# A change to a kernel

A Trainium2 kernel in raw Bass. Each change is traced through the code before it is run; then its result is given, and at the end why.

## The inputs

From the reference program:

~~~python
kernel_name = 'mk_flamingo_gated_d1_seqx_r4_7100e9'
~~~

The reference program's inputs, by name, type and shape:

~~~text
x: float32 [32, 112, 256]
ctx_1024: float32 [32, 375, 256]
g_xattn: float32 [1]
g_ffn: float32 [1]
L0_xattn_wq: float32 [256, 256]
L0_xattn_bq: float32 [256]
L0_xattn_wk: float32 [256, 256]
L0_xattn_bk: float32 [256]
L0_xattn_wv: float32 [256, 256]
L0_xattn_bv: float32 [256]
L0_xattn_wo: float32 [256, 256]
L0_xattn_bo: float32 [256]
L0_ffn_router_w: float32 [256, 8]
L0_ffn_w1: float32 [256, 1024]
L0_ffn_b1: float32 [1024]
L0_ffn_w2: float32 [1024, 256]
L0_ffn_b2: float32 [256]
~~~

## The kernel

This version passes the check below. Parts that the changes do not touch are left out, as marked.

~~~python
from contextlib import ExitStack
import concourse.bass as bass
from concourse import mybir
F32 = mybir.dt.float32
F32R = mybir.dt.float32r
ALU = mybir.AluOpType
ACT = mybir.ActivationFunctionType
AX = mybir.AxisListType
NB, SQ, D = 32, 112, 256
SK = 375
SKP = SK + 1
NH, DH = 16, 16
NPAIR = NH // 2
FF, NE = 1024, 8
GB = 2
NG = NB // GB
TOK = GB * SQ
DC = D // 128
FC = FF // 128
KC, KN = 3, SK // 3
SCALE = float(DH) ** -0.5
EPS = 1e-5
LAG = 4
# ... lines 24 to 30 stand in the diff
    for word in text.split():
        word, _, late = word.replace("-", "+-").partition("+")
        name, _, i = word.partition(".")
        out.append((name, int(i or 0), int(late or 0)))
    return out
ORDER = [stages(text) for text in (
    """dn.0+2 s.11+1 st.4+1 s.12+1 st.5+1 wo+1 st.6+1 s.13+1 k.0 x2n+2 st.7+1 s.14+1 lo.0 st.8+1 ql+1 kl+1
# ... lines 38 to 40 left out
       s.14 cl+1 v.1 st.2 s.15 st.3 v.2 st.4 kl s.0-1 ct-1 st.5 s.1-1 q.0 s.2-1 st.6 st.7 q.1 s.3-1 n2 st.8
       ol+1 pv.0""",
# ... lines 43 to 64 stand in the diff
       q.0 q.1 s.0-1 pv.1 rw.7"""),
    (5, """mt st.8+1 s.1 k.1 s.2 st.9+1 s.3 st.10+1 dh.0+1 qs+1 st.11+1 s.4 pv.2+1 pv.3+1 l1-1 au+1 xb ks s.5
       s.6 v.0 n1 s.7 st.0 s.8 st.1 v.1 st.2 n2 st.3 s.9 s.10 ct"""),
    (32, """m s.11+1 st.4+1 wo+1 st.5+1 s.12+1 st.6+1 pv.0+1 pv.1+1 st.7+1 x2n+2 dn.0+2 x2t st.8+1 st.9+1 dh.1+2
       up.0 s.13+1 st.10+1 st.11+1 rt lo.0 s.14+1 rx s.15+1 up.1 dn.1+2 ol+1 mt pv.2+1 pv.3+1 up.2 rw.0 rw.1
       up.3 up.4 ol-1 lo.1 ol-3 lo.2 rw.2 up.5 au+1 up.6 st.0 st.1 n1 dh.0 st.2 rw.3 st.3 rw.4 lo.3 st.4
       st.5 n2 rw.5 st.6 pv.0 st.7 st.8 rw.6 pv.1 st.9 pv.2 st.10 rw.7 st.11 wo lo.4"""),
    (33, """au+1 lo.5+1 pv.3+1 lo.6+1 n1 lo.7+1 up.7+1 n2 wo x2n+1 dh.1+1 dn.0+1"""),
# ... lines 73 to 95 left out
BANKS = bank_plan()
# ... lines 97 to 100 left out
        self.ring = k % RING
        self.par = k % 2
        self.gpar = (k // GB) % 2
# ... lines 104 to 108 left out
    def count(self, per, off=0):
        return self.it * (8 * per) + self.k * per + off
    def group(self, per=1, off=0):
        return self.it * (8 // GB * per) + (self.k // GB) * per + off
def past(value):
    return not isinstance(value, int) or value > 0
def held(engine, passed, *waits):
    for s, v in waits:
        if past(v):
            engine.wait_ge(s, v)
            engine.sem_inc(passed, 1)
def build(nc, x, ctxT, g_xattn, g_ffn, wq, bq, wk, bk, wv, bv, wo, bo, wr, w1, b1, w2, b2, out):
    with ExitStack() as ctx:
        def sb(name, shape, dt=F32):
            return ctx.enter_context(nc.sbuf_tensor(name, shape, dt))
        def ps(name):
            return ctx.enter_context(nc.psum_tensor(name, [128, 512], F32))
        def sem(name):
            return ctx.enter_context(nc.semaphore(name))
        WQ = [sb("WQ_HI", [128, DC, D], F32R), sb("WQ_LO", [128, DC, D], F32R)]
        WK = [sb("WK_HI", [128, DC, D], F32R), sb("WK_LO", [128, DC, D], F32R)]
        WV = [sb("WV_HI", [128, DC, D], F32R), sb("WV_LO", [128, DC, D], F32R)]
        WO = sb("WO", [128, DC, D])
        WR = sb("WR", [128, DC, NE])
        WR2 = sb("WR2", [128, DC, 2, NE], F32R)
        W1 = [sb("W1_HI", [128, DC, FF], F32R), sb("W1_LO", [128, DC, FF], F32R)]
        W2 = [sb("W2_HI", [128, FC, D], F32R), sb("W2_LO", [128, FC, D], F32R)]
        BQ = sb("BQ", [128, DC])
        BK = sb("BK", [128, DC])
        B1 = sb("B1", [128, FC])
        BV = sb("BV", [KN, D])
        BO = sb("BO", [SQ, D])
        B2 = sb("B2", [SQ, D])
        GATE = sb("GATE", [128, 2])
        TG = sb("TG", [128, 2])
        IDENT = sb("IDENT", [128, 128])
        MHALF = sb("MHALF", [SQ, GB])
        X = sb("X", [SQ, 4, GB, D])
        CTRAW = sb("CTRAW", [128, DC, SK])
        CT = [sb("CT_HI", [128, 2, DC, SKP], F32R), sb("CT_LO", [128, 2, DC, SKP], F32R)]
# ... lines 149 to 151 left out
        RSTD1 = sb("RSTD1", [SQ, GB])
        XN = sb("XN", [SQ, GB, D])
# ... lines 154 to 162 stand in the diff
        MHI = sb("MHI", [NH, SQ], F32R)
        MLO = sb("MLO", [NH, SQ], F32R)
# ... lines 165 to 174 left out
        HG = sb("HG", [128, HR, TOK])
# ... lines 176 to 180 left out
        ZR = sb("ZR", [SQ, 4, GB])
        PR = sb("PR", [SQ, GB, 2])
# ... lines 183 to 190 stand in the diff
        OT = ps("OT")
        TR = ps("TR")
        sp_passed = sem("sp_passed")
        dve_passed = sem("dve_passed")
        pool_passed = sem("pool_passed")
# ... lines 196 to 209 stand in the diff
        x_loaded = [sem("x_loaded0"), sem("x_loaded1")]
# ... lines 211 to 218 stand in the diff
        ident_done = sem("ident_done")
        stats1_done = sem("stats1_done")
# ... lines 221 to 231 left out
        qs_loaded = sem("qs_loaded")
        k_ready = sem("k_ready")
        khi_done = sem("khi_done")
        klo_done = sem("klo_done")
        ks_loaded = [sem("ks_loaded0"), sem("ks_loaded1")]
        khi_moved = [sem(f"khi_moved{k}") for k in range(DIRECT)]
        klo_moved = [sem(f"klo_moved{k}") for k in range(DIRECT)]
# ... lines 239 to 249 left out
        m_loaded = sem("m_loaded")
# ... lines 251 to 274 left out
        lg_done = sem("lg_done")
# ... lines 276 to 285 left out
        dn_ready = sem("dn_ready")
        y_done = sem("y_done")
# ... lines 288 to 312 stand in the diff
                step(At(0, k))
        @block.sync
# ... lines 315 to 391 stand in the diff
                        sp.dma_start(CTRAW[:, :, :], src).then_inc(ct_loaded, 16)
# ... lines 393 to 403 stand in the diff
                        held(sp, sp_passed, (x1_done, b.group(GB, -GB)), (xn_done, b.group(GB, GB)))
# ... lines 405 to 426 stand in the diff
                pool.tensor_tensor(res[:, :], ve[:, :], MHALF[:, :], ALU.pow).then_inc(res_sem, 1)
                latest[0] = (res_sem, n)
            def step(now):
# ... lines 430 to 440 stand in the diff
                        held(pool, pool_passed, (k_ready, last.count(2, 2)), (v_ready, last.count(3, 3)), (ct_loaded, n3.count(16, 16)))
                        pool.tensor_copy(CT[0][:, n3.par, :, 0:SK], CTRAW[:, :, :]).then_inc(ct_hi_done, 1)
# ... lines 443 to 451 left out
                    if op == "lo" and pg.exists:
# ... lines 453 to 456 left out
                        pool.wait_ge(hthi_done, pg.group(FC, i + 1))
                        pool.tensor_tensor(HT[1][:, i, :], HG[:, i % HR, :], HT[0][:, i, :].bitcast(F32),
                                           ALU.subtract).then_inc(htlo_done, 1)
# ... lines 460 to 465 stand in the diff
                        rstd(MV2[:, lg.gpar], VE2, RSTD2, ve2_done, rstd2_done, lg.group(1, 1))
                    if op == "rw" and i == 7 and pg.exists:
# ... lines 468 to 474 left out
                    if op == "xb" and b.shift(1).exists:
                        nxt = b.shift(1)
# ... lines 477 to 482 left out
        def _(act):
            def step(now):
                for stage in now.order:
# ... lines 486 to 488 left out
                    ng, pg = b.shift(GB), b.shift(-LAG)
                    bank = P_BANK[BANKS.get((now.k, stage), 0)]
                    if op in SPLIT:
# ... lines 492 to 504 stand in the diff
                        act.activation(CT[0][:, 0, :, 0:SK], CTRAW[:, :, :], ACT.Copy).then_inc(ct_hi_done, 1)
                    if op == "tg":
                        act.wait_ge(proj_loaded, 16 * N_PROJ)
# ... lines 508 to 513 left out
                    if op == "k" and nn.exists:
                        if nn.k == 0:
                            act.wait_ge(bias_loaded, 32)
                        act.wait_ge(k_ready, nn.count(2, i + 1))
                        if 0 < nn.k <= DIRECT:
# ... lines 519 to 525 stand in the diff
                        if pg.exists:
                            act.wait_ge(lg_ready, pg.group(1, 1))
                        act.activation(XT[0][:, :, :], TURNED, ACT.Copy).then_inc(xthi_done, 1)
                    if op == "q" and ng.exists:
# ... lines 530 to 534 left out
                        act.activation(QHI[:, i, :], bank[:, 0:TOK], ACT.Identity,
                                       bias=BQ[:, i:i + 1]).then_inc(qhi_done, 1)
# ... lines 537 to 543 stand in the diff
                            act.wait_ge(pv_done, prv.count(4, pp - 3))
# ... lines 545 to 560 left out
                    if op == "up" and pg.exists:
                        act.wait_ge(up_ready, pg.group(FC, i + 1))
# ... lines 563 to 569 stand in the diff
                    if op == "rx" and pg.exists:
                        act.wait_ge(diff_done, pg.group(1, 1))
                        act.activation(ER[:, :, :], DIFF[:, :, :], ACT.Exp).then_inc(er_done, 1)
# ... lines 573 to 588 stand in the diff
                    b = now.shift(-late)
# ... lines 590 to 605 stand in the diff
                                          CT[0][:, 0, :, 0:SK].bitcast(F32), ALU.subtract).then_inc(ct_lo_done, 1)
# ... lines 607 to 614 left out
                    if op == "mt" and prv.exists:
# ... lines 616 to 618 left out
                        dve.tensor_tensor(MLO[:, :], TR[0:NH, 0:SQ], MHI[:, :].bitcast(F32),
                                          ALU.subtract).then_inc(mlo_done, 1)
                    if op == "s" and b.exists:
# ... lines 622 to 628 stand in the diff
                            dve.wait_ge(bias_loaded, 32)
                        dve.wait_ge(khi_done, nn.count(2, i + 1))
                        if 0 < nn.k <= DIRECT:
# ... lines 632 to 638 stand in the diff
                        if ng.k == 0:
                            dve.wait_ge(bias_loaded, 32)
# ... lines 641 to 701 left out
                    if op == "rt" and pg.exists:
                        dve.wait_ge(lg_ready, pg.group(1, 1))
# ... lines 704 to 710 stand in the diff
                        dve.tensor_tensor(DIFF[:, :, :], SORTED[:, :, :], SORTED[:, :, 0:1].to_broadcast([SQ, GB, NE]),
                                          ALU.subtract).then_inc(diff_done, 1)
# ... lines 713 to 744 left out
                    if op == "dn" and pg.exists:
# ... lines 746 to 749 left out
                        dve.scalar_tensor_tensor(out=y, in0=bank[0:SQ, 0:D], scalar=WT[:, i:i + 1],
                                                 in1=y, op0=ALU.mult, op1=ALU.add).then_inc(y_done, 1)
# ... lines 752 to 759 stand in the diff
                    pe.wait_ge(s, n)
                last[bank] = [(read_sem, value)]
# ... lines 762 to 767 left out
            def step(now):
                for stage in now.order:
# ... lines 770 to 772 left out
                    ng, pg = b.shift(GB), b.shift(-LAG)
                    p = BANKS.get((now.k, stage), 0)
                    if op == "mt" and prv.exists:
                        take("TR", mlo_done, prv.count(1, 1))
                        pe.wait_ge(max_done, prv.count(16, 16))
                        pe.transpose(TR[0:NH, 0:SQ], NEGM[:, prv.par, :], IDENT[0:SQ, 0:SQ]).then_inc(mt_ready, 1)
# ... lines 779 to 786 stand in the diff
                            else:
                                pe.wait_ge(ks_loaded[b.par], loads_of(b))
# ... lines 789 to 795 stand in the diff
                        if i == 0:
# ... lines 797 to 801 left out
                        for r in range(2):
# ... lines 803 to 822 stand in the diff
                        take("TR", an_done, pp2.count(1, 1))
# ... lines 824 to 845 left out
                    if op == "k" and nn.exists:
# ... lines 847 to 852 stand in the diff
                              lambda part, c: CT[part][:, nn.par, c, :]).then_inc(k_ready, 1)
                    if op == "v" and nn.exists:
# ... lines 855 to 859 left out
                        exact(P_BANK[p][0:KN, 0:D], lambda part, c: CT[part][:, nn.par, c, i * KN:(i + 1) * KN],
# ... lines 861 to 866 stand in the diff
                                mm = pe.transpose(TR[:, c * TOK + t * SQ:c * TOK + (t + 1) * SQ],
# ... lines 868 to 876 left out
                    if op == "x2t" and pg.exists:
                        take("TR", x2tlo_done, pg.group(1, 1))
                        pe.wait_ge(x2n_done, pg.group(GB, GB))
                        for c in range(DC):
                            for t in range(GB):
                                mm = pe.transpose(TR[:, c * TOK + t * SQ:c * TOK + (t + 1) * SQ],
                                                  XN[:, t, c * 128:(c + 1) * 128], IDENT[0:SQ, 0:SQ])
# ... lines 884 to 896 stand in the diff
                            for n, (kc, part) in enumerate((kc, part) for kc in range(DC) for part in XT):
# ... lines 898 to 901 left out
                        mm.then_inc(lg_ready, 1)
# ... lines 903 to 912 stand in the diff
                                   range(0, FC // 2) if op == "dh" else range(FC // 2, FC), last=FC - 1)
# ... lines 914 to 952 left out
~~~

## The check

Each version is built for the chip and then run in the instruction-level simulator with its race detector on. The run must end, and the outputs must be finite and agree with the reference within bounds. A version can fail by a data race, a semaphore race, a deadlock, NaN or inf, wrong values, a read of memory that it has not written, or a refusal by the build. The simulator fills memory that was never written with NaN and refuses most reads of bytes that still belong to an earlier tile.

## Change 1, to the kernel above

~~~diff
--- before.py
+++ after.py
@@ -24,7 +24,7 @@
 RING = 4
 VW = DH + 1
 HR = 3
-W2_PART = 2
+W_PART = 512
 DIRECT = 2
 def stages(text):
     out = []
@@ -43,22 +43,22 @@
     """mt s.4 st.9+1 wo+1 rw.6+1 st.10+1 qs+1 s.5 st.11+1 rw.7+1 s.6 k.0 k.1 m pv.1+1 pv.2+1 pv.3+1 au+1 s.7
        st.0 s.8 v.0 s.9 xb st.1 n1 v.1 st.2 dh.0+1 n2 cl+1 s.10 ks l1-1 st.3""")]
 SPECIAL = {k: stages(text) for k, text in (
-    (-3, """"""),
-    (-2, """cl+1 xl-2 l1 xn cx ct wk k.0 wv k.1 wq xt ka.2 l1-2 kd.1 q.0 q.1 qs v.0 cl v.1 xn-2 tg v.2 v.0-1
-       v.1-1 kd.0 ct-1"""),
+    (-3, """zh zi ld.0 ld.1 ld.2 ld.3 ld.4 ld.5 ld.6 ld.7 zp"""),
+    (-2, """cl+1 xl-2 l1 zr zq zv zy zo xn cx ct wk k.0 wv k.1 wq xt ka.2 l1-2 kd.0 q.0 q.1 qs v.0 cl v.1 xn-2 tg
+       v.2 v.0-1 v.1-1 ka.1 ct-1 lw.0"""),
     (-1, """k.0 k.1 xt-1 v.2"""),
-    (0, """s.0 s.1 s.2 s.3 s.4 ql+1 kd.1+1 s.5 kd.0+1 s.6 s.7 ka.2+1 s.8 lw2.0 s.9 s.10 s.11 lw1 q.0 on+1 s.12
-       s.13 ct q.1 s.14 s.15 k.0"""),
-    (1, """mt k.1+1 v.0+1 cl+2 s.0 s.1 w2.0 qs+1 s.2 m s.3 w1 st.0 ks+1 s.4 s.5 st.1 cl+1 kl+1 k.0 k.1 s.6 st.2
-       s.7 st.3 v.1+1 st.4 s.8 s.9 ql st.5 st.6 ks l1-1 on+1 ct st.7 s.10 pv.0 s.11 xn-1 st.8 st.9 pv.1
-       st.10 lw2.1 s.12 v.2+1 s.13 s.14 st.11 v.0 pv.2 s.15 v.1 s.0-1 s.1-1"""),
-    (2, """mt v.2+1 s.2 s.3 au+1 m pv.3+1 s.4 s.5 s.6 kl+1 k.0 st.0 s.7 cl+1 s.8 st.1 w2.1 k.1 s.9 ct st.2 s.10
-       v.0 st.3 v.1 n1 lw2.2 pv.0 st.4 s.11 v.2 s.12 st.5 s.13 xt st.6 st.7 xl s.14 st.8 ks wl m-1 st.9 n2
-       s.15 q.0 on+1 pv.1 s.0-1 cl bo s.1-1 xb+3 w2.2 lw2.3 pv.2 qs"""),
-    (3, """mt s.2 q.1+1 k.0 st.10+1 s.3 st.11+1 k.1 ks s.4 pv.3+1 s.5 v.0 kl+1 au+1 s.6 st.0 st.1 s.7 ql on+1 n1
-       wr st.2 st.3 s.8 st.4 wo+1 s.9 n2 m-1 s.10 st.5 wo ct w2.3 x2n+1 st.6 s.11 cl s.12 ks-1 pv.0 pv.1
-       st.7 st.8 k.0-1 pv.2 x2t-1 s.13 st.9 s.14 lo.0-1 st.10 k.1-1 st.11 s.15 up.0-1 pv.3 rt-1 lo.1-1
-       up.1-1"""),
+    (0, """s.0 w.0 lw.1 s.1 s.2 s.3 s.4 ql+1 kd.0+1 s.5 kd.1+1 s.6 s.7 ka.2+1 s.8 s.9 s.10 s.11 q.0 on+1 s.12
+       s.13 ct q.1 s.14 s.15 cl+1 w.1 lw.2 k.0"""),
+    (1, """mt k.1+1 v.0+1 w.2 s.0 s.1 qs+1 s.2 m s.3 st.0 ks+1 s.4 s.5 st.1 cl+1 kl+1 k.0 k.1 s.6 st.2 s.7 st.3
+       v.1+1 st.4 s.8 s.9 ql st.5 st.6 ks l1-1 on+1 ct st.7 s.10 pv.0 s.11 xn-1 st.8 st.9 pv.1 st.10 s.12
+       v.2+1 s.13 s.14 st.11 v.0 pv.2 s.15 v.1 s.0-1 s.1-1 lw.3"""),
+    (2, """mt v.2+1 w.3 s.2 s.3 au+1 m pv.3+1 s.4 s.5 s.6 kl+1 k.0 st.0 s.7 cl+1 s.8 st.1 k.1 s.9 ct st.2 s.10
+       lw.4 v.0 st.3 v.1 n1 pv.0 st.4 s.11 v.2 s.12 st.5 s.13 xt st.6 st.7 xl s.14 st.8 ks wl m-1 st.9 n2
+       s.15 q.0 on+1 pv.1 s.0-1 cl bo s.1-1 xb+3 pv.2 qs w.4 lw.5"""),
+    (3, """mt w.5 s.2 q.1+1 k.0 st.10+1 s.3 st.11+1 k.1 ks s.4 pv.3+1 s.5 lw.6 v.0 kl+1 au+1 s.6 st.0 st.1 s.7
+       ql on+1 n1 wr st.2 st.3 w.6 lw.7 s.8 st.4 wo+1 s.9 n2 m-1 s.10 st.5 wo ct x2n+1 st.6 s.11 cl s.12
+       ks-1 pv.0 pv.1 st.7 st.8 k.0-1 pv.2 w.7 x2t-1 s.13 st.9 s.14 lo.0-1 st.10 k.1-1 st.11 s.15 up.0-1
+       pv.3 rt-1 lo.1-1 up.1-1"""),
     (4, """mt up.2 up.3 au+1 xl lo.2 l1 up.4 up.5 xn v.1+1 s.0 s.1 xb+3 xb+1 st.0 kl+1 v.2+1 lo.3 st.1 s.2 st.2
        s.3 v.0 s.4 lo.4 st.3 rx kl s.5 st.4 n1 s.6 cl rw.0 up.6 s.7 rw.1 up.7 ct s.8 rw.2 lo.5 n2 s.9 v.1
        m-1 st.5 rw.3 s.10 s.11 lo.6 xt v.2 s.12 s.13 k.0-1 rw.4 rw.5 st.6 wo pv.0 rw.6 s.14 st.7 lo.7 s.15
@@ -154,9 +154,9 @@
         XT = [sb("XT_HI", [128, DC, TOK], F32R), sb("XT_LO", [128, DC, TOK], F32R)]
         QHI = sb("QHI", [128, DC, TOK], F32R)
         QLO = sb("QLO", [128, DC, TOK], F32R)
-        QS = sb("QS", [128, NH, RING * SQ], F32R)
-        KHI = sb("KHI", [128, DC, SK], F32R)
-        KLO = sb("KLO", [128, DC, SK], F32R)
+        QS = sb("QS", [128, 2, 2, NPAIR, TOK], F32R)
+        KHI = sb("KHI", [128, DC, SKP], F32R)
+        KLO = sb("KLO", [128, DC, SKP], F32R)
         KS = sb("KS", [128, RING, NPAIR, SKP], F32R)
         VA = sb("VA", [KN, RING, KC, NH, VW])
         NEGM = sb("NEGM", [SQ, 2, NH])
@@ -183,8 +183,8 @@
         WN = sb("WN", [SQ, GB, 2])
         WS = sb("WS", [SQ, GB])
         WT = sb("WT", [SQ, GB])
-        KD = nc.dram_tensor("k_parts", (2, 2, NPAIR, 32, SK), F32, kind="Internal").ap()
-        QD = nc.dram_tensor("q_parts", (2, 2, DC, 4, DH, TOK), F32, kind="Internal").ap()
+        KD = nc.dram_tensor("k_parts", (2, 2, 32, NPAIR * SKP), F32, kind="Internal").ap()
+        QD = nc.dram_tensor("q_parts", (2, 2, DH, NPAIR * TOK), F32, kind="Internal").ap()
         S_BANK = [ps("S0"), ps("S1")]
         T_BANK = [ps("T0"), ps("T1")]
         P_BANK = [ps("P0"), ps("P1")]
@@ -196,14 +196,12 @@
         wk_loaded = sem("wk_loaded")
         wv_loaded = sem("wv_loaded")
         wq_loaded = sem("wq_loaded")
-        w1_loaded = sem("w1_loaded")
-        w2_loaded = sem("w2_loaded")
+        w_loaded = sem("w_loaded")
         wk_split = sem("wk_split")
         wv_split = sem("wv_split")
         wq_split = sem("wq_split")
-        w1_split = sem("w1_split")
         wr_split = sem("wr_split")
-        w2_split = sem("w2_split")
+        w_split = sem("w_split")
         bias_loaded = sem("bias_loaded")
         proj_loaded = sem("proj_loaded")
         rest_loaded = sem("rest_loaded")
@@ -211,8 +209,13 @@
         ct_loaded = sem("ct_loaded")
         ct_hi_done = sem("ct_hi_done")
         ct_lo_done = sem("ct_lo_done")
-        pool_zeroed = sem("pool_zeroed")
-        dve_zeroed = sem("dve_zeroed")
+        pads_zeroed = sem("pads_zeroed")
+        qs_low_zeroed = sem("qs_low_zeroed")
+        qs_high_zeroed = sem("qs_high_zeroed")
+        qs_next_zeroed = sem("qs_next_zeroed")
+        ot_zeroed = sem("ot_zeroed")
+        va_ones_done = sem("va_ones_done")
+        mhalf_done = sem("mhalf_done")
         ones_done = sem("ones_done")
         tanh_done = sem("tanh_done")
         bo_done = sem("bo_done")
@@ -288,25 +291,34 @@
         out_stored = sem("out_stored")
         QS_LOADS = 3 * 2
         N_PROJ = 1 + 2
-        N_REST = 1 + 2 + 2
+        N_REST = 1 + 2 + 1 + 4
         TURNED = TR[:, 0:DC * TOK].rearrange("p (c n) -> p c n", c=DC)
         B2W = XN[:, 0, :]
         PT = PROBS[:, :].rearrange("p (k n) -> p k n", k=KC)
         def raw(first, chunks, width):
             return PROBS[:, first:first + chunks * width].rearrange("p (c n) -> p c n", c=chunks)
-        W1_IN, WK_IN, WV_IN, WQ_IN = raw(0, DC, FF), raw(DC * FF, DC, D), raw(DC * (FF + D), DC, D), raw(DC * (FF + 2 * D), DC, D)
-        W2_IN = HG[:, :, :].rearrange("p r n -> p (r n)")[:, 0:W2_PART * D].rearrange("p (c n) -> p c n", c=W2_PART)
-        def w2_part(i):
-            return slice(W2_PART * i, min(W2_PART * (i + 1), FC))
+        THIRD = NH * SQ
+        WK_IN, WV_IN, WQ_IN = raw(0, DC, D), raw(THIRD, DC, D), raw(2 * THIRD, DC, D)
+        W_IN = HG[:, :, :].rearrange("p r n -> p (r n)")[:, 0:W_PART]
+        def w_part(i):
+            if i < 4:
+                c, n = i % 2, slice(W_PART * (i // 2), W_PART * (i // 2 + 1))
+                return w1[c * 128:(c + 1) * 128, n], W_IN, W1[0][:, c, n], W1[1][:, c, n]
+            c = slice(2 * (i - 4), 2 * (i - 3))
+            return (w2[c.start * 128:c.stop * 128].rearrange("(c p) n -> p c n", p=128),
+                    W_IN.rearrange("p (c n) -> p c n", c=2), W2[0][:, c, :], W2[1][:, c, :])
         def loads_of(b):
-            return 48 * ((b.k - DIRECT) // 2 + 1)
+            return 32 * ((b.k - DIRECT) // 2 + 1)
+        def head(h):
+            return 2 * NPAIR // DC * (h // 2 % DC) + 2 * (h // 2 // DC) + h % 2
         def move_k(engine, b, row):
-            part, moved = (KLO, klo_moved) if row == 1 else (KHI, khi_moved)
+            part, moved = (KLO, klo_moved) if row == 0 else (KHI, khi_moved)
             for p in range(4):
-                engine.dma_start(KS[32 * row:32 * row + 32, b.ring, p:NPAIR:4, 0:SK].bitcast(F32),
+                engine.dma_start(KS[32 * row:32 * row + 32, b.ring, DC * p:DC * (p + 1), :].bitcast(F32),
                                  part[32 * p:32 * p + 32, :, :].bitcast(F32)).then_inc(moved[b.k], 16)
         SPLIT = {"wk": (WK_IN, WK, wk_loaded, wk_split), "wq": (WQ_IN, WQ, wq_loaded, wq_split),
-                 "wv": (WV_IN, WV, wv_loaded, wv_split), "w1": (W1_IN, W1, w1_loaded, w1_split)}
+                 "wv": (WV_IN, WV, wv_loaded, wv_split)}
+        LOW_ON_DVE = ("wk", "wq")
         block = ctx.enter_context(nc.Block())
         def run(engine, step):
             for k in range(FIRST, LAST + 1):
@@ -315,77 +327,88 @@
         def _(sp):
             def load(dst, src, loaded):
                 sp.dma_start(dst, src).then_inc(loaded, 16)
-            load(X[:, 0, :, :], x[0:GB].rearrange("j q d -> q j d"), x_loaded[0])
-            load(WQ_IN, wq.rearrange("(c p) n -> p c n", p=128), wq_loaded)
-            load(CTRAW[:, :, :], ctxT[0].rearrange("p (c n) -> p c n", c=DC), ct_loaded)
-            load(WK_IN, wk.rearrange("(c p) n -> p c n", p=128), wk_loaded)
-            load(BQ[:, :], bq, bias_loaded)
-            load(BK[:, :], bk, bias_loaded)
-            load(WV_IN, wv.rearrange("(c p) n -> p c n", p=128), wv_loaded)
-            load(BV[:, :], bv.partition_broadcast(KN), proj_loaded)
-            for i, src in enumerate((g_xattn, g_ffn)):
-                load(GATE[:, i:i + 1], src.partition_broadcast(128), proj_loaded)
-            load(X[:, 1, :, :], x[GB:2 * GB].rearrange("j q d -> q j d"), x_loaded[1])
             def at(first, n):
                 return slice(first, first + n) if isinstance(first, int) else bass.ds(sp.snap(first), n)
             def stack_q(g):
-                cols = slice(GB * g.gpar * SQ, GB * (g.gpar + 1) * SQ)
                 for row, part in ((0, 0), (1, 0), (2, 1)):
                     for hh in range(2):
                         r0 = 32 * row + DH * hh
-                        sp.dma_start(QS[r0:r0 + DH, hh:NH:2, cols].bitcast(F32),
-                                     QD[part, hh].rearrange("c p r n -> r (c p) n")).then_inc(qs_loaded, 16)
+                        sp.dma_start(QS[r0:r0 + DH, g.gpar, hh, :, :].bitcast(F32),
+                                     QD[part, hh].rearrange("r (g n) -> r g n", g=NPAIR)).then_inc(qs_loaded, 16)
             def step(now):
                 for op, i, late in now.order:
                     b = now.shift(-late)
                     nxt, nn, n4 = b.shift(1), b.shift(2), b.shift(4)
                     prv, ng, pg = b.shift(-1), b.shift(GB), b.shift(-LAG)
-                    if op == "lw1":
-                        load(W1_IN, w1.rearrange("(c p) n -> p c n", p=128), w1_loaded)
-                    if op == "lw2":
-                        part = w2_part(i)
+                    if op == "ld":
+                        if i == 0:
+                            load(X[:, 0, :, :], x[0:GB].rearrange("j q d -> q j d"), x_loaded[0])
+                        if i == 1:
+                            load(WQ_IN, wq.rearrange("(c p) n -> p c n", p=128), wq_loaded)
+                        if i == 2:
+                            load(CTRAW[:, :, :], ctxT[0].rearrange("p (c n) -> p c n", c=DC), ct_loaded)
+                        if i == 3:
+                            load(WK_IN, wk.rearrange("(c p) n -> p c n", p=128), wk_loaded)
+                        if i == 4:
+                            load(BQ[:, :], bq, bias_loaded)
+                            load(BK[:, :], bk, bias_loaded)
+                        if i == 5:
+                            load(WV_IN, wv.rearrange("(c p) n -> p c n", p=128), wv_loaded)
+                        if i == 6:
+                            load(BV[:, :], bv.partition_broadcast(KN), proj_loaded)
+                            for col, src in enumerate((g_xattn, g_ffn)):
+                                load(GATE[:, col:col + 1], src.partition_broadcast(128), proj_loaded)
+                        if i == 7:
+                            load(X[:, 1, :, :], x[GB:2 * GB].rearrange("j q d -> q j d"), x_loaded[1])
+                    if op == "lw":
+                        src, raw_in, _, _ = w_part(i)
                         if i:
-                            sp.wait_ge(w2_split, 2 * i)
-                        load(W2_IN[:, 0:part.stop - part.start, :],
-                             w2[part.start * 128:part.stop * 128].rearrange("(c p) n -> p c n", p=128), w2_loaded)
+                            sp.wait_ge(w_split, 2 * i)
+                        load(raw_in, src, w_loaded)
                     if op == "wl":
                         load(B1[:, :], b1, rest_loaded)
                         load(BO[:, :], bo.partition_broadcast(SQ), rest_loaded)
                         load(B2[:, :], b2.partition_broadcast(SQ), rest_loaded)
-                        for dst, src in ((WO, wo), (WR, wr)):
-                            load(dst[:, :, :], src.rearrange("(c p) n -> p c n", p=128), rest_loaded)
+                        load(WR[:, :, :], wr.rearrange("(c p) n -> p c n", p=128), rest_loaded)
+                        for i in range(2):
+                            for c in range(DC):
+                                load(WO[64 * i + 32 * c:64 * i + 32 * c + 32, :, :],
+                                     wo[128 * c + 32 * i:128 * c + 32 * i + 96].rearrange("(k r) n -> r k n", r=32)[:, 0:3:2, :],
+                                     rest_loaded)
                     if op == "m" and prv.exists:
-                        cols = slice(prv.ring * SQ, (prv.ring + 1) * SQ)
+                        cols = slice(prv.j * SQ, (prv.j + 1) * SQ)
                         held(sp, sp_passed, (mhi_done, prv.count(1, 1)))
-                        sp.dma_start(QS[96:97, :, cols].bitcast(F32), MHI[:, :].bitcast(F32)).then_inc(m_loaded, 16)
+                        sp.dma_start(QS[96:97, prv.gpar, :, :, cols].bitcast(F32), MHI[:, :].bitcast(F32)).then_inc(m_loaded, 16)
                         held(sp, sp_passed, (mlo_done, prv.count(1, 1)))
-                        sp.dma_start(QS[97:98, :, cols].bitcast(F32), MLO[:, :].bitcast(F32)).then_inc(m_loaded, 16)
+                        sp.dma_start(QS[97:98, prv.gpar, :, :, cols].bitcast(F32), MLO[:, :].bitcast(F32)).then_inc(m_loaded, 16)
                     if op == "ql" and nxt.exists:
                         held(sp, sp_passed, (qhi_stored, nxt.group(32, 32)), (qlo_stored, nxt.group(32, 32)),
                              (st_ready, b.group(12 * GB)))
                         if b.k == -1:
-                            sp.wait_ge(pool_zeroed, 3)
-                            sp.wait_ge(dve_zeroed, 5)
+                            sp.wait_ge(qs_low_zeroed, 1)
+                            sp.wait_ge(qs_high_zeroed, 1)
+                        if nxt.k == GB:
+                            sp.wait_ge(qs_next_zeroed, 1)
                         stack_q(nxt)
                     if op == "kd":
-                        held(sp, sp_passed, (klo_done if i == 1 else khi_done, nn.count(2, 2)))
+                        held(sp, sp_passed, (klo_done if i == 0 else khi_done, nn.count(2, 2)))
                         move_k(sp, nn, i)
                     if op == "ks" and nn.exists:
-                        held(sp, sp_passed, (ks_loaded[nn.par], loads_of(nn) - 48), (khi_done, nn.count(2, 2)))
-                        sp.dma_start(KD[nn.par, 0].rearrange("(c p) r n -> (p r) c n", c=DC),
+                        held(sp, sp_passed, (ks_loaded[nn.par], loads_of(nn) - 32), (khi_done, nn.count(2, 2)))
+                        sp.dma_start(KD[nn.par, 0].rearrange("r (p n) -> p r n", p=4),
                                      KHI[:, :, :].bitcast(F32)).then_inc(khi_stored, 16)
                         held(sp, sp_passed, (klo_done, nn.count(2, 2)))
-                        sp.dma_start(KD[nn.par, 1].rearrange("(c p) r n -> (p r) c n", c=DC),
+                        sp.dma_start(KD[nn.par, 1].rearrange("r (p n) -> p r n", p=4),
                                      KLO[:, :, :].bitcast(F32)).then_inc(klo_stored, 16)
                     if op == "kl" and nn.exists:
                         stored = nn.count(16, 16 - 16 * DIRECT)
                         held(sp, sp_passed, (st_ready, nn.count(12, -36)), (khi_stored, stored))
-                        for row in (0, 2):
-                            sp.dma_start(KS[32 * row:32 * row + 32, nn.ring, :, 0:SK].bitcast(F32),
-                                         KD[nn.par, 0].rearrange("g r n -> r g n")).then_inc(ks_loaded[nn.par], 16)
+                        sp.dma_start(KS[32:96, nn.ring, :, :].rearrange("p g n -> p (g n)").bitcast(F32),
+                                     KD[nn.par, 0].unsqueeze(0).to_broadcast([2, 32, NPAIR * SKP])
+                                     ).then_inc(ks_loaded[nn.par], 16)
                         held(sp, sp_passed, (klo_stored, stored))
-                        sp.dma_start(KS[32:64, nn.ring, :, 0:SK].bitcast(F32),
-                                     KD[nn.par, 1].rearrange("g r n -> r g n")).then_inc(ks_loaded[nn.par], 16)
+                        sp.dma_start(KS[0:32, nn.ring, :, :].rearrange("p g n -> p (g n)").bitcast(F32),
+                                     KD[nn.par, 1]).then_inc(ks_loaded[nn.par], 16)
                     if op == "cl" and n4.exists:
                         src = ctxT[n4.k:n4.k + 1].rearrange("o p (c n) -> (o p) c n", c=DC)
                         held(sp, sp_passed, (ct_lo_done, n4.count(1)))
@@ -393,11 +416,11 @@
                     if op == "qs" and ng.exists:
                         held(sp, sp_passed, (qs_loaded, ng.group(QS_LOADS * 16)), (qhi_done, ng.group(DC, DC)))
                         for hh in range(2):
-                            sp.dma_start(QD[0, hh].rearrange("c p r n -> (p r) c n"),
+                            sp.dma_start(QD[0, hh].rearrange("r (p n) -> p r n", p=4),
                                          QHI[64 * hh:64 * hh + 64, :, :].bitcast(F32)).then_inc(qhi_stored, 16)
                         held(sp, sp_passed, (qlo_done, ng.group(DC, DC)))
                         for hh in range(2):
-                            sp.dma_start(QD[1, hh].rearrange("c p r n -> (p r) c n"),
+                            sp.dma_start(QD[1, hh].rearrange("r (p n) -> p r n", p=4),
                                          QLO[64 * hh:64 * hh + 64, :, :].bitcast(F32)).then_inc(qlo_stored, 16)
                     if op == "xl" and b.exists and b.shift(2 * GB).exists:
                         src = x[at(b.group(GB, 2 * GB), GB)].rearrange("j q d -> q j d")
@@ -405,22 +428,13 @@
                         sp.dma_start(X[:, b.shift(2 * GB).gquad, :, :], src).then_inc(x_loaded[b.gpar], 16)
                     if op == "ol" and pg.exists:
                         dst = out[at(pg.group(GB), GB)].rearrange("j q d -> q j d")
-                        held(sp, sp_passed, (y_done, pg.group(GB, 2 * GB)))
+                        held(sp, sp_passed, (y_done, pg.group(GB, GB)))
                         sp.dma_start(dst, X1[:, pg.gpar, :, :]).then_inc(out_stored, 16)
             run(sp, step)
             sp.wait_ge(out_stored, 16 * NG)
         @block.gpsimd
         def _(pool):
-            pool.memset(MHALF[:, :], -0.5).then_inc(pool_zeroed, 1)
-            pool.memset(VA[:, :, :, :, DH:VW], 1.0).then_inc(pool_zeroed, 1)
-            pool.memset(QS[:, 0:NH // 2, :].bitcast(F32), 0.0).then_inc(pool_zeroed, 1)
-            pool.memset(IDENT[:, :], 0.0).then_inc(ident_done, 1)
-            pool.wait_ge(ident_done, 1)
-            pool.affine_select(out=IDENT[:, :], in_=IDENT[:, :], compare_op=ALU.not_equal, fill=1.0,
-                               base=0, pattern=[[-1, 128]], channel_multiplier=1).then_inc(ident_done, 1)
-            pool.wait_ge(pool_zeroed, 3)
-            pool.wait_ge(dve_zeroed, 3)
-            latest = [(dve_zeroed, 3)]
+            latest = [(ident_done, 2)]
             def rstd(mv, ve, res, ve_sem, res_sem, n):
                 pool.tensor_scalar(ve[:, :], mv[:, :, 1], EPS, None, ALU.add).then_inc(ve_sem, 1)
                 pool.wait_ge(ve_sem, n)
@@ -430,11 +444,39 @@
                 for op, i, late in now.order:
                     b = now.shift(-late)
                     ng, lg, pg = b.shift(GB), b.shift(-GB), b.shift(-LAG)
+                    if op == "zh":
+                        pool.memset(MHALF[:, :], -0.5).then_inc(mhalf_done, 1)
+                    if op == "zi":
+                        pool.memset(IDENT[:, :], 0.0).then_inc(ident_done, 1)
+                        pool.wait_ge(ident_done, 1)
+                        pool.affine_select(out=IDENT[:, :], in_=IDENT[:, :], compare_op=ALU.not_equal, fill=1.0,
+                                           base=0, pattern=[[-1, 128]], channel_multiplier=1).then_inc(ident_done, 1)
+                    if op == "zr":
+                        pool.memset(QS[:, 0, 0, :, :].bitcast(F32), 0.0).then_inc(qs_low_zeroed, 1)
+                        latest[0] = (qs_low_zeroed, 1)
+                    if op == "zy":
+                        pool.memset(QS[:, 1, :, :, :].bitcast(F32), 0.0).then_inc(qs_next_zeroed, 1)
+                        latest[0] = (qs_next_zeroed, 1)
+                    if op == "zv":
+                        pool.memset(VA[:, :, :, :, DH:VW], 1.0).then_inc(va_ones_done, 1)
+                        latest[0] = (va_ones_done, 1)
+                    if op in SPLIT and op not in LOW_ON_DVE:
+                        raw_in, parts, _, split = SPLIT[op]
+                        pool.wait_ge(split, 1)
+                        pool.tensor_tensor(parts[1][:, :, :], raw_in, parts[0][:, :, :].bitcast(F32),
+                                           ALU.subtract).then_inc(split, 1)
+                        latest[0] = (split, 2)
+                    if op == "w":
+                        _, raw_in, high, low = w_part(i)
+                        pool.wait_ge(w_split, 2 * i + 1)
+                        pool.tensor_tensor(low, raw_in, high.bitcast(F32), ALU.subtract).then_inc(w_split, 1)
+                        latest[0] = (w_split, 2 * i + 2)
                     if op == "bo":
                         pool.wait_ge(tanh_done, 1)
                         pool.wait_ge(rest_loaded, 16 * N_REST)
                         pool.tensor_scalar(BO[:, :], BO[:, :], TG[0:SQ, 0:1], None, ALU.mult).then_inc(bo_done, 1)
                         pool.wait_ge(bo_done, 1)
+                        latest[0] = (bo_done, 1)
                     if op == "ct" and b.shift(3).exists:
                         n3 = b.shift(3)
                         last = n3.shift(-2)
@@ -460,6 +502,8 @@
                         latest[0] = (htlo_done, pg.group(FC, i + 1))
                     if op == "l1" and ng.exists:
                         held(pool, pool_passed, (mv1_done, ng.group(GB, GB)))
+                        if ng.k == 0:
+                            pool.wait_ge(mhalf_done, 1)
                         rstd(MV1[:, :], VE1, RSTD1, ve1_done, rstd1_done, ng.group(1, 1))
                     if op == "x2n" and lg.exists:
                         held(pool, pool_passed, (mv2_done, lg.group(GB, GB)))
@@ -492,13 +536,12 @@
                         raw_in, parts, loaded, split = SPLIT[op]
                         act.wait_ge(loaded, 16)
                         act.activation(parts[0][:, :, :], raw_in, ACT.Copy).then_inc(split, 1)
-                    if op == "w2":
-                        part = w2_part(i)
-                        act.wait_ge(w2_loaded, 16 * (i + 1))
-                        act.activation(W2[0][:, part, :], W2_IN[:, 0:part.stop - part.start, :],
-                                       ACT.Copy).then_inc(w2_split, 1)
+                    if op == "w":
+                        _, raw_in, high, _ = w_part(i)
+                        act.wait_ge(w_loaded, 16 * (i + 1))
+                        act.activation(high, raw_in, ACT.Copy).then_inc(w_split, 1)
                     if op == "ka":
-                        act.wait_ge(klo_done if i == 1 else khi_done, nn.count(2, 2))
+                        act.wait_ge(klo_done if i == 0 else khi_done, nn.count(2, 2))
                         move_k(act, nn, i)
                     if op == "cx":
                         act.wait_ge(ct_loaded, 16)
@@ -519,7 +562,7 @@
                             act.wait_ge(khi_moved[nn.k - 1], 2 * 4 * 16)
                         elif nn.k > DIRECT:
                             act.wait_ge(khi_stored, nn.count(16, -16 * DIRECT))
-                        act.activation(KHI[:, i, :], bank[:, 0:SK], ACT.Identity,
+                        act.activation(KHI[:, i, :], bank[:, 0:SKP], ACT.Identity,
                                        bias=BK[:, i:i + 1]).then_inc(khi_done, 1)
                     if op == "xt" and ng.exists:
                         act.wait_ge(xt_ready, ng.group(1, 1))
@@ -537,7 +580,7 @@
                     if op == "st" and prv.exists:
                         pp, k = i // KC, i % KC
                         if prv.k == 0 and i == 0:
-                            for split in (wk_split, wq_split, wv_split, w1_split):
+                            for split in (wk_split, wq_split, wv_split):
                                 act.wait_ge(split, 2)
                         act.wait_ge(st_ready, prv.count(12, i + 1))
                         if past(prv.count(4, pp - 3)):
@@ -563,7 +606,7 @@
                         if past(pg.group(FC, i + 1 - HR)):
                             act.wait_ge(htlo_done, pg.group(FC, i + 1 - HR))
                         if pg.k == 0 and i == 0:
-                            act.wait_ge(w2_split, 8)
+                            act.wait_ge(w_split, 16)
                             act.wait_ge(rest_loaded, 16 * N_REST)
                         act.activation(HG[:, i % HR, :], bank[:, 0:TOK], ACT.Gelu_apprx_tanh,
                                        bias=B1[:, i:i + 1]).then_inc(gelu_done, 1)
@@ -573,16 +616,6 @@
             run(act, step)
         @block.vector
         def _(dve):
-            dve.memset(KS[:, :, :, SK:SKP].bitcast(F32), 0.0).then_inc(dve_zeroed, 1)
-            for part in CT:
-                dve.memset(part[:, :, :, SK:SKP].bitcast(F32), 0.0).then_inc(dve_zeroed, 1)
-            dve.memset(QS[:, NH // 2:NH, :].bitcast(F32), 0.0).then_inc(dve_zeroed, 1)
-            dve.memset(OT[:, :], 0.0).then_inc(dve_zeroed, 1)
-            dve.memset(ZR[:, :, :], 0.0).then_inc(lg_done, 1)
-            dve.memset(WT[:, :], 0.0).then_inc(y_done, GB)
-            dve.wait_ge(lg_done, 1)
-            dve.wait_ge(y_done, GB)
-            dve.wait_ge(dve_zeroed, 5)
             def step(now):
                 for stage in now.order:
                     op, i, late = stage
@@ -590,16 +623,18 @@
                     nn, prv, pp2 = b.shift(2), b.shift(-1), b.shift(-2)
                     ng, lg, pg = b.shift(GB), b.shift(-GB), b.shift(-LAG)
                     bank = P_BANK[BANKS.get((now.k, stage), 0)]
-                    if op in SPLIT:
+                    if op == "zp":
+                        for part in CT:
+                            dve.memset(part[:, :, :, SK:SKP].bitcast(F32), 0.0).then_inc(pads_zeroed, 1)
+                    if op == "zq":
+                        dve.memset(QS[:, 0, 1, :, :].bitcast(F32), 0.0).then_inc(qs_high_zeroed, 1)
+                    if op == "zo":
+                        dve.memset(OT[:, :], 0.0).then_inc(ot_zeroed, 1)
+                    if op in SPLIT and op in LOW_ON_DVE:
                         raw_in, parts, _, split = SPLIT[op]
                         dve.wait_ge(split, 1)
                         dve.tensor_tensor(parts[1][:, :, :], raw_in, parts[0][:, :, :].bitcast(F32),
                                           ALU.subtract).then_inc(split, 1)
-                    if op == "w2":
-                        part = w2_part(i)
-                        dve.wait_ge(w2_split, 2 * i + 1)
-                        dve.tensor_tensor(W2[1][:, part, :], W2_IN[:, 0:part.stop - part.start, :],
-                                          W2[0][:, part, :].bitcast(F32), ALU.subtract).then_inc(w2_split, 1)
                     if op == "cx":
                         dve.wait_ge(ct_hi_done, 1)
                         dve.tensor_tensor(CT[1][:, 0, :, 0:SK], CTRAW[:, :, :],
@@ -622,7 +657,8 @@
                         dve.wait_ge(s_ready, b.count(16, i + 1))
                         if i == 0 and past(b.count(1, -1)):
                             dve.wait_ge(mt_ready, b.count(1, -1))
-                        dve.tensor_reduce(NEGM[:, b.par, i:i + 1], S_BANK[i % 2][0:SQ, 0:SK], AX.X, ALU.max,
+                        col = NPAIR * (i % 2) + i // 2
+                        dve.tensor_reduce(NEGM[:, b.par, col:col + 1], S_BANK[i % 2][0:SQ, 0:SK], AX.X, ALU.max,
                                           negate=True).then_inc(max_done, 1)
                     if op == "k" and nn.exists:
                         if nn.k == 0:
@@ -632,7 +668,7 @@
                             dve.wait_ge(klo_moved[nn.k - 1], 4 * 16)
                         elif nn.k > DIRECT:
                             dve.wait_ge(klo_stored, nn.count(16, -16 * DIRECT))
-                        dve.scalar_tensor_tensor(out=KLO[:, i, :], in0=bank[:, 0:SK], scalar=BK[:, i:i + 1],
+                        dve.scalar_tensor_tensor(out=KLO[:, i, :], in0=bank[:, 0:SKP], scalar=BK[:, i:i + 1],
                                                  in1=KHI[:, i, :].bitcast(F32), op0=ALU.add,
                                                  op1=ALU.subtract).then_inc(klo_done, 1)
                     if op == "q" and ng.exists:
@@ -704,7 +740,7 @@
                         dve.tensor_reduce(LG[:, :, :],
                                           TR[0:SQ, 0:GB * 2 * NE].rearrange("p (t h e) -> p t e h", t=GB, h=2),
                                           AX.X, ALU.add).then_inc(lg_done, 1)
-                        held(dve, dve_passed, (lg_done, pg.group(1, 2)))
+                        held(dve, dve_passed, (lg_done, pg.group(1, 1)))
                         for t in range(GB):
                             dve.max(SORTED[:, t, :], LG[:, t, :]).then_inc(sort_done, 1)
                         dve.wait_ge(sort_done, pg.group(GB, GB))
@@ -752,8 +788,6 @@
             run(dve, step)
         @block.tensor
         def _(pe):
-            pe.wait_ge(dve_zeroed, 3)
-            pe.wait_ge(ident_done, 2)
             last = {0: [], 1: [], "TR": []}
             def take(bank, read_sem, value):
                 for s, n in last[bank]:
@@ -779,8 +813,10 @@
                     if op == "s" and b.exists:
                         if i == 0:
                             if b.k == 0:
-                                pe.wait_ge(pool_zeroed, 3)
-                                pe.wait_ge(dve_zeroed, 5)
+                                pe.wait_ge(qs_low_zeroed, 1)
+                                pe.wait_ge(qs_high_zeroed, 1)
+                            if b.k == GB:
+                                pe.wait_ge(qs_next_zeroed, 1)
                             if b.k < DIRECT:
                                 pe.wait_ge(khi_moved[b.k], 2 * 4 * 16)
                                 pe.wait_ge(klo_moved[b.k], 4 * 16)
@@ -789,7 +825,7 @@
                             pe.wait_ge(qs_loaded, b.group(QS_LOADS * 16, QS_LOADS * 16))
                         if past(b.count(16, i - 1)):
                             pe.wait_ge(max_done, b.count(16, i - 1))
-                        pe.matmul(S_BANK[i % 2][0:SQ, 0:SKP], QS[0:96, i, b.ring * SQ:(b.ring + 1) * SQ],
+                        pe.matmul(S_BANK[i % 2][0:SQ, 0:SKP], QS[0:96, b.gpar, i % 2, i // 2, b.j * SQ:(b.j + 1) * SQ],
                                   KS[0:96, b.ring, i // 2, :], start=True, stop=True).then_inc(s_ready, 1)
                     if op == "st" and prv.exists:
                         pp, k = i // KC, i % KC
@@ -803,20 +839,23 @@
                             pair = 2 * pp + r
                             mm = pe.matmul(T_BANK[i % 2][0:KN, r * 2 * SQ:(r + 1) * 2 * SQ],
                                            KS[0:98, prv.ring, pair, k * KN:(k + 1) * KN],
-                                           QS[0:98, 2 * pair:2 * pair + 2, prv.ring * SQ:(prv.ring + 1) * SQ],
+                                           QS[0:98, prv.gpar, :, pair, prv.j * SQ:(prv.j + 1) * SQ],
                                            start=True, stop=True)
                         mm.then_inc(st_ready, 1)
                     if op == "pv" and prv.exists:
                         if i == 0:
                             if past(prv.count(1)):
                                 pe.wait_ge(au_done, prv.count(1))
+                            if prv.k == 0:
+                                pe.wait_ge(ot_zeroed, 1)
+                                pe.wait_ge(va_ones_done, 1)
                             pe.wait_ge(v_done, prv.count(3, 3))
                         pe.wait_ge(exp_done, prv.count(12, KC * (i + 1)))
                         for k in range(KC):
                             for j in range(4):
                                 h = 4 * i + j
                                 mm = pe.matmul(OT[32 * j:32 * j + VW, i * SQ:(i + 1) * SQ],
-                                               VA[:, prv.ring, k, h, :], PT[0:KN, k, h * SQ:(h + 1) * SQ],
+                                               VA[:, prv.ring, k, head(h), :], PT[0:KN, k, h * SQ:(h + 1) * SQ],
                                                start=(k == 0), stop=(k == KC - 1))
                         mm.then_inc(pv_done, 1)
                     if op == "n1" and pp2.exists:
@@ -847,6 +886,7 @@
                         take(p, klo_done, nn.count(2, i + 1))
                         if nn.k == 0:
                             pe.wait_ge(wk_split, 2)
+                            pe.wait_ge(pads_zeroed, 2)
                         if i == 0:
                             pe.wait_ge(ct_lo_done, nn.count(1, 1))
                         exact(P_BANK[p][:, 0:SKP], lambda part, c: WK[part][:, c, i * 128:(i + 1) * 128],
@@ -861,6 +901,8 @@
                               lambda part, c: WV[part][:, c, :]).then_inc(v_ready, 1)
                     if op == "xt" and ng.exists:
                         take("TR", xtlo_done, ng.group(1, 1))
+                        if ng.k == 0:
+                            pe.wait_ge(ident_done, 2)
                         pe.wait_ge(xn_done, ng.group(GB, GB))
                         for c in range(DC):
                             for t in range(GB):
@@ -884,13 +926,13 @@
                         mm.then_inc(x2t_ready, 1)
                     if op == "up" and pg.exists:
                         take(p, gelu_done, pg.group(FC, i + 1))
-                        if pg.k == 0 and i == 0:
-                            pe.wait_ge(w1_split, 2)
+                        if pg.k == 0 and i in (0, FC // 2):
+                            pe.wait_ge(w_split, 4 if i == 0 else 8)
                         pe.wait_ge(x2tlo_done, pg.group(1, 1))
                         exact(P_BANK[p][:, 0:TOK], lambda part, c: W1[part][:, c, i * 128:(i + 1) * 128],
                               lambda part, c: XT[part][:, c, :]).then_inc(up_ready, 1)
                     if op == "rt" and pg.exists:
-                        take("TR", lg_done, pg.group(1, 2))
+                        take("TR", lg_done, pg.group(1, 1))
                         if pg.k == 0:
                             pe.wait_ge(wr_split, 2)
                         for t in range(GB):
@@ -903,10 +945,12 @@
                     if op in ("dh", "dn") and pg.exists:
                         if op == "dh":
                             if pg.k == 0 and i == 0:
-                                pe.wait_ge(w2_split, 8)
-                            take(p, y_done, pg.group(GB, i + 1 + GB))
+                                pe.wait_ge(w_split, 12)
+                            take(p, y_done, pg.group(GB, i + 1))
                             pe.wait_ge(htlo_done, pg.group(FC, FC // 2))
                         else:
+                            if pg.k == 0 and i == 0:
+                                pe.wait_ge(w_split, 16)
                             pe.wait_ge(htlo_done, pg.group(FC, FC))
                         mm = exact(P_BANK[p][0:SQ, 0:D], lambda part, c: HT[part][:, c, i * SQ:(i + 1) * SQ],
                                    lambda part, c: W2[part][:, c, :],
~~~

### Trace

1. Hunks in order.
 - `W2_PART` becomes `W_PART = 512`.
 - The stage strings gain `ld`, `z*`, `lw.0-7`, `w.0-7`; `cl` and `kd` move.
 - QS becomes [128,2,2,NPAIR,TOK]; KHI/KLO widen to SKP; KD/QD are reshaped.
 - `w1_*`/`w2_*` merge into `w_loaded`/`w_split`; the zero semaphores are split by purpose.
 - N_REST, raw regions, `w_part`, `loads_of`, `head` and `move_k` change.
 - SP preloads move to stage -3; the ks/kl/qs/ql/m/wl DMAs are rewritten.
 - Pool takes the wv and w low parts plus zh/zi/zr/zy/zv. DVE loses its preamble, including the KS pad, ZR and WT memsets.
 - PE waits are relocated; `lg_done` and `y_done` offsets drop.

2. Row pairing. QS row groups 0,1,2 hold QHI,QHI,QLO. `move_k` and `kl` put KLO in KS rows 0-31 and KHI in 32-95. The products are QHI·KLO + QHI·KHI + QLO·KHI, the same three terms. The direct path uses `kd.0` for low, `kd.1`/`ka.1` and `ka.2` for high. Block 0 has ka.2, kd.0, ka.1; block 1 has kd.0+1, kd.1+1, ka.2+1. That gives `khi_moved` 2·4·16 and `klo_moved` 4·16, as awaited.

3. Head order. `DC*p:DC*(p+1)` makes pair g = 2p+c, and the KD/QD views `r (p n)` with n=(c, column) give the same g. The true head is 8c+2p+hh. `head(h)` computes 8·(g%2)+2·(g//2)+hh: slot 2 → 8, slot 5 → 3, slot 15 → 15. PV takes VA by `head(h)` and PT by slot, so they match.

4. Does WO follow? Slot row 64p+32c+r lies in chunk kk=p//2 at partition 64i+32c+r, with p=2kk+i. The true row is 128c+64kk+32i+r. The load starts at 128c+32i and picks k=0,2 of 32-row groups, offsets 0 and 64. The largest slice end is 128+32+96=256, in bounds. There are 4 loads; N_REST = 3+1+4 = 8 agrees.

5. Maximum rows. NEGM column 8·(i%2)+i//2 becomes MHI row (hh, pair). The destination `QS[96:97, gpar, :, :, cols]` walks hh then pair over 16·112 elements. st reads `[0:98, gpar, :, pair, ...]`, hh-major, into T columns for slots 2·pair+hh. Consistent. Index `j` replaces part of `ring`: k%4 = 2·gpar+k%2; the definition of `j` is in left-out lines.

6. DMA shapes. Is [4,32,752] against [128,2,376] acceptable? Both hold 96256 elements in the same order, and the SBUF side keeps partitions in dim 0. The kernel's earlier `QS[96:97, :, cols]` (rank 3) from `MHI[:, :]` (rank 2) shows that equal rank is not demanded. The q stores are 4·16·448 = 64·2·224. The broadcast kl source is 2·32·3008 = 64·3008, and only the source repeats.

7. Is the KS pad unwritten now that its memset is gone? `s` reads `KS[0:96, ..., :]`, 376 columns. `k` evacuates `bank[:, 0:SKP]` and all move/kl DMAs carry SKP columns, so rows 0-95 of the pad are written. st reads only to column 375, so the pad of rows 96-97 is unused. CT pads are zeroed by `zp`, and PE waits `pads_zeroed` 2 before block 0's k.

8. QS zeroing. Group 0: `qs_low_zeroed` and `qs_high_zeroed` are awaited by SP in `ql+1` at stage 0 (b.k=-1) and by PE at b.k=0. Group 1: stage 1's `ql` has nxt.k=2 and waits `qs_next_zeroed`; PE waits it at b.k=2. Row 96 of group 1 is written only after `mhi_done` of block 2, behind that PE wait.

9. Load counts. `kl` now issues two DMAs: 32 per block. Block 2 → `loads_of`=32, block 4 → 64; ks waits 0 and 32. KS reuse waits st_ready 12·nn-36, the last st of nn-4. KD and QD reloads keep the store waits.

10. Weight pipeline. W_IN is 512 of HG's 672 words. Load i waits `w_split` 2i, ACT brings it to 2i+1, Pool waits for that and makes 2i+2. Only one chunk is in flight, so no increment can stand in for another. W1 columns 0-511 are chunks 0,1 → 4; all of W1 → 8; W2 chunks 0-3 → 12; all → 16. These match `up` i=0, i=4, `dh`, `dn`. ACT's first gelu into HG waits 16.

11. Deadlock through the new SP waits? Stage 0: `lw.1` needs w.0 from ACT and Pool, whose earlier work is fed by stages -3 to -1. Then ql, kd, kd, `cl+1`, `lw.2`. Pool's `ct` (context 3) needs ct_loaded 64; `cl+1` supplies it before SP stops at `lw.2`, and Pool's w.1 follows ct. ACT's w.1 follows q.1, which needs QS loads already issued. `lw.3` needs 6 from w.2 early in stage 1. `lw.4` follows w.3. Stage 2's `lw.5` follows w.4, and Pool's `bo` before it needs `wl`, already issued. Stage 3 alternates w.5, lw.6, w.6, lw.7, w.7. Context loads 3,4,5,6,7 stay in order. No cycle appears.

12. Raw regions. PROBS holds WK, WV, WQ at 0, 1792, 3584, each 512 wide and disjoint. The first exp waits all three splits at 2. WV's low part on Pool is an SBUF-only subtract, legal for it; `wv_split` goes 1 then 2.

13. Relocated waits. IDENT's first printed PE use is xt of group 0, with ident_done 2. MHALF is awaited at ng.k=0. OT and VA ones are awaited at pv of block 0.

14. Removed ZR and WT memsets. They had preloaded `lg_done` by 1 and `y_done` by 2. Printed users all dropped accordingly: `take` and `held` on lg_done to 1, ol to (GB,GB), dh to i+1. For group 0, dh.0 hands over at y_done 1, dh.1 at 2, and the store waits 2. Writers of ZR and WT, and any further y_done wait, lie in left-out lines; no printed line shows a read before a write.

15. Stage -3. Its previously empty SPECIAL entry fits a stage already visited, though FIRST is left out. Every preload there has a handler.

16. Weighing. Layout, counts and ordering close in the printed lines. The riskiest new access is the KS/WO head permutation; `head(h)` and the `0:3:2` WO load close it. The remaining doubt is ZR/WT in unseen lines. The forecast is a pass.

Verdict before the run: it passes the check (chance of passing: 77 in 100).

### Result

The version deadlocked.

~~~text
DeadlockException: Deadlock detected!
simulate(): machine quiescent with 45 timeline(s) still parked — deadlock:
  core 0 I-1422: parked on SemWait { wait: SyncWait { sync_type: semaphore, id: 111, ant_name: Some("w_split"), wait_mode: sem_ge_imm, wait_value: Some(11), wait_reg: None }, receive_overhead_ns: 35 }
  core 0 I-216: parked on SemWait { wait: SyncWait { sync_type: semaphore, id: 141, ant_name: Some("qhi_done"), wait_mode: sem_ge_imm, wait_value: Some(6), wait_reg: None }, receive_overhead_ns: 0 }
  core 0 I-2761: parked on SemWait { wait: SyncWait { sync_type: semaphore, id: 106, ant_name: Some("w_loaded"), wait_mode: sem_ge_imm, wait_value: Some(96), wait_reg: None }, receive_overhead_ns: 8 }
  core 0 I-5102: parked on SemWait { wait: SyncWait { sync_type: semaphore, id: 141, ant_name: Some("qhi_done"), wait_mode: sem_ge_imm, wait_value: Some(6), wait_reg: None }, receive_overhead_ns: 11 }
  core 0 I-8389: parked on SemWait { wait: SyncWait { sync_type: semaphore, id: 142, ant_name: Some("qlo_done"), wait_mode: sem_ge_imm, wait_value: Some(6), wait_reg: None }, receive_overhead_ns: 29 }
[cut]
~~~

## Trying a fix

The message, cut after five waits, shows a ring between stages 2 and 3. `w_loaded` 96 is the Scalar engine's wait in `w.5`, 16·(5+1). `w_split` 11 is Pool's in `w.5`, 2·5+1. A `qhi_done` wait for 6 is SP's in `qs` of stage 2: block 4's group is 2, so DC·2+DC = 6. The sixth increment comes from `q.1+1` in stage 3, which the Scalar engine meets only after `w.5`. `w.5` needs `lw.5`, but the changed stage 2 line ends `qs w.4 lw.5`, so SP meets it after `qs`. The other `qhi_done` wait and `qlo_done` 6 are likely the Vector and Tensor engines in the same `q.1`. SP must issue `lw.5` before it waits in `qs`. Moving `w.5` behind `q.1+1` would also serve, but would hold the weight chain behind a projection.

~~~diff
--- before.py
+++ after.py
@@ -55,5 +55,5 @@
     (2, """mt v.2+1 w.3 s.2 s.3 au+1 m pv.3+1 s.4 s.5 s.6 kl+1 k.0 st.0 s.7 cl+1 s.8 st.1 k.1 s.9 ct st.2 s.10
        lw.4 v.0 st.3 v.1 n1 pv.0 st.4 s.11 v.2 s.12 st.5 s.13 xt st.6 st.7 xl s.14 st.8 ks wl m-1 st.9 n2
-       s.15 q.0 on+1 pv.1 s.0-1 cl bo s.1-1 xb+3 pv.2 qs w.4 lw.5"""),
+       s.15 q.0 on+1 pv.1 s.0-1 cl bo s.1-1 xb+3 pv.2 w.4 lw.5 qs"""),
     (3, """mt w.5 s.2 q.1+1 k.0 st.10+1 s.3 st.11+1 k.1 ks s.4 pv.3+1 s.5 lw.6 v.0 kl+1 au+1 s.6 st.0 st.1 s.7
        ql on+1 n1 wr st.2 st.3 w.6 lw.7 s.8 st.4 wo+1 s.9 n2 m-1 s.10 st.5 wo ct x2n+1 st.6 s.11 cl s.12
~~~

SP now waits only for `w_split` 10 before `lw.5`. The Scalar engine and Pool had both reached `w.5`, so `w.4` does not need `qs`. The load frees `w.5`, then `q.1+1`, then `qs`. In stage 3 `lw.6` follows `ks`, whose k parts precede `w.6`, and `lw.7` follows `ql`, whose `st` work precedes `w.7`. No count or buffer changes. The risk is a hidden second fault in the new layouts or in left-out lines. Chance of passing: 75 in 100.

The patched version passed the check.

The run confirms that issuing `lw.5` before `qs` breaks the ring and that no second fault stops the check; the patched version was not run on a chip. The patch cures the fault and keeps the whole change. It adds no order that the lists did not already force: `qs` could not finish before `q.1+1`, which stands behind `w.5`, in any case. The alternative of moving `w.5` was not run, and placing the Vector and Tensor waits in `q.1` was a guess at left-out lines. For the Tensor engine the printed lines speak against it: `take` waits for the values recorded at the bank's previous use and then records its own, so a wait for the `qlo_done` value that `q.1` itself brings about would come in a later step that takes the same bank. The ring does not rest on either placement.

## Why change 1 failed

The rule comes from the code: each engine runs its list in order and its waits block, so a load must not stand behind a wait that is met only after the load's consumer. Before the change, stage 2 had `lw2.3 pv.2 qs`, and in stage 3 `w2.3` came after `q.1+1`. The Trainium skill's page "Debugging Trainium Hangs" lists unsatisfiable semaphore waits among hang causes, so a chip would hang too (not run).

The trace in hindsight. Step 11 went wrong. It raised the right question, whether the new SP waits can deadlock, but for stage 2's `lw.5` wrote only that it "follows w.4" and looked at `bo`. SP skips `w.4`. The SP op just before `lw.5` is `qs`, and its wait was never evaluated.

The step also wrote "Stage 3 alternates w.5, lw.6, w.6, lw.7, w.7" and closed with "No cycle appears", without listing what ACT must still do behind `w.5`. It did such a check for stage 0, noting that `w.1` follows `q.1`, and did not repeat it for the group whose `q.1` comes late as `q.1+1`.

The printed code was enough: the wait in `qs` and the two stage lists settle it. Step 16 repeated the error when it said that ordering closes in the printed lines, and it placed the remaining doubt in ZR and WT. The patched version passed with those memsets still removed, so that doubt did not decide the check.

To carry over. When load and consume steps are inserted into per-engine ordered lists, evaluate each blocking wait the loading engine meets before every new load, and check that the increments it needs are not queued behind the consumer of that load, including steps deferred to the next stage.
